# A change to a kernel

A Trainium2 kernel in raw Bass. Each change is traced through the code before it is run; then its result is given, and at the end why.

## The inputs

The reference program's inputs, by name, type and shape:

~~~text
x: float32 [2, 1024, 256]
ctx_1024: float32 [2, 77, 256]
fside_1x16xSxS2_0: float32 [1, 16, 1024, 77]
mask_BxS2_bk0: bool [2, 77]
g_xattn: float32 [4]
g_ffn: float32 [4]
L0_xattn_Wq: float32 [256, 256]
L0_xattn_bq: float32 [256]
L0_xattn_Wk: float32 [256, 256]
L0_xattn_bk: float32 [256]
L0_xattn_Wv: float32 [256, 256]
L0_xattn_bv: float32 [256]
L0_xattn_Wp: float32 [256, 256]
L0_xattn_bp: float32 [256]
L0_ffn_W_fc: float32 [1024, 256]
L0_ffn_b_fc: float32 [1024]
L0_ffn_A_fc: float32 [16, 256]
L0_ffn_B_fc: float32 [1024, 16]
L0_ffn_W_proj: float32 [256, 1024]
L0_ffn_b_proj: float32 [256]
L0_ffn_A_proj: float32 [16, 1024]
L0_ffn_B_proj: float32 [256, 16]
L1_xattn_W_a: float32 [256, 256]
L1_xattn_W_p: float32 [100, 256]
L1_xattn_V_p: float32 [1, 100]
L1_ffn_ln_g: float32 [256]
L1_ffn_ln_b: float32 [256]
L1_ffn_w_qkv_l: float32 [256, 1536]
L1_ffn_w_out_l: float32 [512, 256]
L1_ffn_null_q: float32 [256]
L1_ffn_rt_q: float32 [1, 256]
L1_ffn_rt_kv: float32 [1, 256]
L1_ffn_rms_g: float32 [256]
L1_ffn_w_q_h: float32 [256, 512]
L1_ffn_w_kv_h: float32 [256, 8, 128]
L1_ffn_null_kv: float32 [2, 8, 64]
L1_ffn_w_out_h: float32 [512, 256]
L2_xattn_w_sim: float32 [768]
L2_xattn_b_sim: float32 [1]
L2_xattn_W_qv: float32 [1024, 256]
L2_xattn_b_qv: float32 [256]
L2_ffn_wf: float32 [256, 256]
L2_ffn_uf: float32 [256, 256]
L2_ffn_bf: float32 [256]
L2_ffn_wi: float32 [256, 256]
L2_ffn_ui: float32 [256, 256]
L2_ffn_bi: float32 [256]
L2_ffn_wc: float32 [256, 256]
L2_ffn_uc: float32 [256, 256]
L2_ffn_bc: float32 [256]
L2_ffn_wo: float32 [256, 256]
L2_ffn_uo: float32 [256, 256]
L2_ffn_bo: float32 [256]
L2_ffn_in_c: float32 [256]
L3_xattn_q_w: float32 [256, 256]
L3_xattn_q_b: float32 [256]
L3_xattn_k_w: float32 [256, 256]
L3_xattn_k_b: float32 [256]
L3_xattn_v_w: float32 [256, 256]
L3_xattn_v_b: float32 [256]
L3_xattn_o_w: float32 [256, 256]
L3_xattn_o_b: float32 [256]
L3_ffn_gate_w: float32 [16, 256]
L3_ffn_w1: float32 [16, 256, 128]
L3_ffn_w3: float32 [16, 256, 128]
L3_ffn_w2: float32 [16, 128, 256]
~~~

## The kernel

This version passes the check below. Parts that the changes do not touch are left out, as marked.

~~~python
from contextlib import ExitStack
import numpy as np
import concourse.bass as bass
from concourse import mybir
F32 = mybir.dt.float32
BF16 = mybir.dt.bfloat16
U8 = mybir.dt.uint8
I32 = mybir.dt.int32
ALU = mybir.AluOpType
ACT = mybir.ActivationFunctionType
AX = mybir.AxisListType
P = 128
B, S, D = 2, 1024, 256
NT = B * S // P
HT = S // P
DC = D // P
# ... lines 17 to 21 left out
SK = {"A": SC + 1, "G": SC}
# ... lines 23 to 27 left out
HDH = H8 * DH
WINDOW = 64
HC = HDH // P
NQ, NKV = 256, 512
FETCH, SEQ_CAP = 9.0 / 8.0, 2048
NE, TOP, INTER = 16, 4, 128
# ... lines 34 to 36 left out
PACKS = {
# ... lines 38 to 53 left out
    at, out = 0, {}
# ... lines 55 to 60 left out
        self.eng, self.sem, self.base, self.k, self.i, self.per = eng, sem, 0, 0, None, 0
    def link(self, ins):
        ins.then_inc(self.sem, 1)
        self.k += 1
        if self.i is None:
            self.eng.wait_ge(self.sem, self.base + self.k)
        else:
            self.eng.wait_ge(self.sem, self.i * self.per + (self.base + self.k))
# ... lines 69 to 82 left out
        self.base, self.i, self.k = self.base + trips * self.per, None, 0
def nth(i, per, k):
    return i * per + (k + 1)
# ... lines 86 to 113 left out
    for each, count in TOTALS[name].items():
# ... lines 115 to 117 left out
def build(nc, ins, out):
    ctx = ExitStack()
    with ctx:
        def sb(name, shape, dt=F32):
            return ctx.enter_context(nc.sbuf_tensor(name, shape, dt))
        sems = {}
        def sem(name):
            if name not in sems:
                sems[name] = ctx.enter_context(nc.semaphore(name))
            return sems[name]
        x = sb("x", [P, NT, D])
        hall = sb("hall", [P, NT, D])
        work = sb("work", [P, 9216])
        stats = sb("stats", [P, NT, 6])
        mean = sb("mean", [P, NT, 1])
        rstd = sb("rstd", [P, NT, 1])
        small = sb("small", [P, 512])
# ... lines 135 to 141 stand in the diff
        big = sb("big", [P, 12288])
        dpack = sb("dpack", [P, columns(PACKS["D"])[1]])
        place, at_big, at_d = {"D": dpack}, 0, 0
# ... lines 145 to 154 left out
        packs, pk = {}, {}
# ... lines 156 to 164 left out
        ps = ctx.enter_context(nc.psum_tensor("ps", [P, 8, 512], F32))
        ident = pk["const"]["ident"]
        ones = pk["const"]["ones"]
        def carve(specs, base=work, at=0):
            views = {}
            for name, dims in specs:
                n = int(np.prod(dims))
                assert at + n <= base.shape[1], name
                v = base[:, at:at + n]
                at += n
                if len(dims) == 2:
                    v = v.rearrange("p (a b) -> p a b", a=dims[0])
                elif len(dims) == 3:
                    v = v.rearrange("p (a b c) -> p a b c", a=dims[0], b=dims[1])
                elif len(dims) == 4:
                    v = v.rearrange("p (a b c d) -> p a b c d", a=dims[0], b=dims[1], c=dims[2])
                views[name] = v
            return views
        hall_rows = nc.dram_tensor("hall_rows", (B * S, D), F32, kind="Internal").ap()
        NJ = B * S * TOP // P + NE
        expert_rows = nc.dram_tensor("expert_rows", (NJ * P, D), F32, kind="Internal").ap()
        score_rows = nc.dram_tensor("score_rows", (2 * B * HT, P), F32, kind="Internal").ap()
        hflat = hall[:, :, :].rearrange("p t d -> p (t d)")
        VBLOCKS = [(0, 0), (1, 0), (1, 1), (2, 1), (2, 2), (3, 2), (3, 3), (4, 3)]
        NVB, NCHUNK = len(VBLOCKS), 5
        SHIFT_AT = 162
# ... lines 191 to 197 left out
                nc.tensor.matmul(ps[:, bank, :], ident, pk["const"]["slots"], start=True, stop=True)
# ... lines 199 to 203 left out
        S_TILES, HPT = 4, 2
        XT_BANK, Q_BANK, PT_BANK = 6, 5, 6
        CTXK_BANK, CTXV_BANK = 4, 7
# ... lines 207 to 698 left out
            chain_dve.link(nc.vector.tensor_reduce(small[:, 300 + k:301 + k], pk["B"][("fc", "proj")[k]], AX.X, ALU.max,
                                                   apply_absolute_value=True))
        MAX_AT, QUANT_AT = 4, 5
        QCOLS = 512
# ... lines 703 to 784 left out
                    mm.then_inc(sem("y_ps"), 1)
# ... lines 786 to 798 left out
                                         bias=pk["B"]["bfc"][:, f:f + 1]).then_inc(sem("B_h_ready"), 1)
# ... lines 800 to 816 left out
                    dve.wait_ge(sem("y_ps"), nth(n, B, b) + done("B", "y_ps"))
                    finish(n + b * HT, ps[:, 5 + b, 0:D], rw["B"]["bproj"], 4, BW["tmp"][:, b, :], sem("x_new"))
# ... lines 819 to 825 left out
        CG, CN = 2, HT // 2
        CT = B * CN
        CW = carve([("xn", (2, B, D)), ("xnT", (2, DC, B * P)), ("hidT", (B * P,)), ("keys", (DC, B * SC)), ("score", (CG, B, CN, SC)),
# ... lines 829 to 885 left out
                                     start=True, stop=True).then_inc(sem("y_ps"), 1)
# ... lines 887 to 926 left out
                    act.wait_ge(sem("y_ps"), 4 * (r + 1) + done("C", "y_ps"))
# ... lines 928 to 967 left out
                link(ve.tensor_tensor(CW["step"], edge, over_s(pos[:, 2, :], SC + 1), ALU.subtract))
                link(ve.tensor_scalar(CW["step"], CW["step"], 0.0, float(WIN), ALU.max, ALU.min))
                link(ve.tensor_tensor(CW["count"], CW["step"][:, :, 1:SC + 1], CW["step"][:, :, 0:SC], ALU.subtract))
            def shifted(g):
                e = CW["e"][:, g]
                link(ve.tensor_scalar(e, CW["count"], 0.0, NEG, ALU.is_equal, ALU.mult))
# ... lines 974 to 979 left out
                link(ve.tensor_tensor(a, a, CW["count"], ALU.mult))
# ... lines 981 to 984 left out
                link(ve.tensor_tensor(e, e, CW["count"], ALU.mult))
# ... lines 986 to 992 left out
                    dve.wait_ge(sem("y_ps"), (2 * g + r) * 4 + k + B + done("C", "y_ps"))
# ... lines 994 to 1028 left out
        def sim_pe(pe):
# ... lines 1030 to 1091 left out
                mm.then_inc(sem("y_ps"), 1)
# ... lines 1093 to 1133 left out
            for i in range(2, HT):
                if i + 1 < HT:
                    weigh(i + 1)
                if i + 2 < HT:
                    turn_a(i + 2)
# ... lines 1139 to 1152 stand in the diff
                                           bass.bass_isa.ReduceOp.max).then_inc(sem("E_mall_ready"), 1)
        def sim_act(act):
# ... lines 1155 to 1185 left out
                nc.vector.tensor_scalar(EW["RT"][:, c, :], ctxT[:, c, :], w["w3"][:, c:c + 1], w["w1"][:, c:c + 1],
                                        ALU.mult, ALU.add).then_inc(sem("E_step"), 1)
# ... lines 1188 to 1229 left out
                    dve.wait_ge(sem("y_ps"), nth(i, B, b) + done("E", "y_ps"))
# ... lines 1231 to 1350 left out
                mm.then_inc(sem("y_ps"), FJ)
# ... lines 1352 to 1428 left out
                dve.wait_ge(sem("y_ps"), (s + 1) * FJ + done("F", "y_ps"))
# ... lines 1430 to 1453 left out
            update(FS - 1)
# ... lines 1455 to 1466 stand in the diff
        def over_t(v):
            return v.rearrange("p (g o) -> p g o", o=1).to_broadcast([P, NG, HT])
        SPAN = S + P
        LB = carve([("xnT", (DC, SPAN)), ("kT", (HC, SPAN)), ("v", (HT, HDH))], big)
        LW = carve([("qT", (HC, S)), ("p", (2, 4, 2 * P)), ("pT", (2, 8 * P)), ("oT", (HC, P)), ("nm", (2, 4)), ("sum", (2, 4)),
                    ("rs", (2, 4)), ("sT", (P + 1,)), ("eT", (P + 1,))])
        xn_next = sb("xn_next", [P, 2, D])
        light_xn = lambda n: xn_next[:, n % 2, :]
# ... lines 1475 to 1488 stand in the diff
        onek = sb("onek", [P, B, NKV // P])
        lane = sb("lane", [P, 1])[:, :]
        slot_idx = sb("slot_idx", [P, B, NSLOT // P], mybir.dt.uint32)
        ONE_STEP = 2.0 ** 24
        GATHERED = [hall[:, b * NSLOT // P:(b + 1) * NSLOT // P, :] for b in range(B)]
# ... lines 1494 to 1496 left out
        QC, KC = NQ // P, NKV // P
# ... lines 1498 to 1501 left out
        QGROUPS = [(c, half) for c in range(HC) for half in range(2)]
        KGROUPS = QGROUPS
        NQK = len(QGROUPS) + len(KGROUPS)
        QK_BANK = [1, 2, 3, 4, 7, 0]
# ... lines 1506 to 1511 stand in the diff
            dve.wait_ge(sem("D_in"), LOADS["D"])
            def deviations(b):
# ... lines 1514 to 1524 left out
                ve.tensor_scalar(DEV[:, 2, tiles], var, float(D), None, ALU.mult).then_inc(sem("var"), 1)
                dve.wait_ge(sem("std"), b + 1 + done("D", "std"))
                link(ve.reciprocal(DEV[:, 0:2, tiles], DEV[:, 0:2, tiles]))
            sT, eT, flow = LW["sT"][0:NR], LW["eT"][0:NR], RT["flow"][0:NR]
            group, turned, which = RT["group"][0:NR], RT["turned"][0:NR], RT["which"][0:NR]
# ... lines 1530 to 1540 left out
            def token_scores():
                for t in range(NT):
                    if t >= 2:
                        dve.wait_ge(sem("D_h_read"), 2 * (t - 1))
                    for k, rt in enumerate(("rtq", "rtkv")):
                        ve.scalar_tensor_tensor(out=LW["junk"][:, t % 2, k, :], in0=x[:, t, :], scalar=mean[:, t, :], in1=r[rt],
                                                op0=ALU.subtract, op1=ALU.mult,
                                                accum_out=s_cols[:, t + k * NT, :]).then_inc(sem("D_h_read"), 1)
            def row_scales():
                dve.wait_ge(sem("D_h_read"), 2 * NT)
                s = RT["s"].rearrange("p (k b) t -> p k (b t)", k=2)
                ve.tensor_tensor(s, s, DEV[:, 0:1, :].to_broadcast([P, 2, NT]), ALU.mult).then_inc(sem("D_h_read"), 1)
# ... lines 1553 to 1557 left out
                ve.tensor_scalar(RT["scale"], norm, float(D) ** 0.5, None, ALU.mult).then_inc(sem("D_scale"), 1)
            def selected_ones():
# ... lines 1560 to 1567 stand in the diff
                    link(ve.memset(RT["k"][:, rr * B:(rr + 1) * B], float(k)))
                link(ve.tensor_reduce(which, ident[0:NR, 0:NR].rearrange("p (g t) -> p g t", g=NG), AX.X, ALU.add))
                wide = which.rearrange("p (g o) -> p g o", o=1).to_broadcast([NR, NG, HT])
                half = group.rearrange("p (g t) -> p g t", g=NG)
# ... lines 1572 to 1582 left out
            def spell_start(i):
                if i:
                    bits = th.bitcast(I32)
# ... lines 1586 to 1591 left out
            def rounds(first, count):
                for k in range(first, first + count):
# ... lines 1594 to 1597 left out
                    link(ve.tensor_scalar(flow, eT[:, 0:P], eT[:, P:P + 1] if k % SPELL == 0 else th, 0.0, ALU.min, ALU.add,
                                          accum_out=part))
                    link(ve.transpose(turned, part.to_broadcast([NR, NR])))
                    share = ve.scalar_tensor_tensor(out=flow[:, 0:NR], in0=turned, scalar=1.0, in1=group, op0=ALU.mult, op1=ALU.mult,
                                                    accum_out=th)
# ... lines 1603 to 1606 left out
            def final_scores():
# ... lines 1608 to 1620 stand in the diff
                link(ve.memset(heads(0, 0), NEG))
                link(ve.memset(heads(0, 3 * WINDOW), NEG))
                ve.memset(heads(WINDOW, 0), NEG).then_inc(sem("D_blocked"), 1)
            def take_v(b, j):
                dve.wait_ge(sem("D_v_ps"), nth(b, NV, j))
                ve.tensor_copy(LB["v"][:, j, :], ps[:, V_BANK[j], :]).then_inc(sem("D_v_ready"), 1)
            def row_max(n, u):
                dve.wait_ge(sem("s_ps"), nth(n, 2, u) + done("D", "s_ps"))
                ve.tensor_reduce(LW["nm"][:, u, :], ps[:, 1 + 2 * u:3 + 2 * u, :].rearrange("p k (h s) -> p (k h) s", h=2),
                                 AX.X, ALU.max, negate=True).then_inc(sem("D_nm_ready"), 1)
# ... lines 1631 to 1633 left out
            def update(n):
                dve.wait_ge(sem("D_scaled"), n + 1)
                dve.wait_ge(sem("y_ps"), nth(n, 1, 0) + done("D", "y_ps"))
                ve.scalar_tensor_tensor(out=x[:, n, :], in0=ps[:, 0, 0:D], scalar=gates[:, 5:6], in1=x[:, n, :],
                                        op0=ALU.mult, op1=ALU.add).then_inc(sem("D_x_light"), 1)
            def take_next(n):
                dve.wait_ge(sem("xT_ps"), HT + n + 1 + done("D", "xT_ps"))
                for lo, hi, at in light_spans(HT + n):
                    for c in range(DC):
                        a = ve.tensor_scalar(LB["xnT"][:, c, at:at + hi - lo], light_xT_ps(HT + n)[:, c * P + lo:c * P + hi],
                                             w["lng"][:, c:c + 1], w["lnb"][:, c:c + 1], ALU.mult, ALU.add)
# ... lines 1645 to 1651 stand in the diff
                    else:
                        rounds(i // 2 * SPELL, 2)
                else:
                    rounds(i // 2 * SPELL + (2 if slot == 0 else 5), 3 if slot == 0 else 2)
            def tile(b, i):
# ... lines 1657 to 1662 stand in the diff
                if b == 0:
# ... lines 1664 to 1672 left out
            for b in range(B):
# ... lines 1674 to 1692 left out
                else:
                    for i in range(HT // 2, SPELLS):
# ... lines 1695 to 1700 stand in the diff
                row_max(b * HT, 0)
                take_v(b, NV // 2)
# ... lines 1703 to 1708 stand in the diff
                    dve.wait_ge(sem("D_sT_ps"), 2)
                    ve.tensor_copy(flat32(RT["sc"]), ps[:, 0, 0:NR]).then_inc(sem("D_sc_taken"), 1)
                    dve.wait_ge(sem("D_sc_taken"), 1)
                    selected_ones()
                for i in range(HT):
# ... lines 1714 to 1719 stand in the diff
            eT, sT = LW["eT"][0:NR], LW["sT"][0:NR]
            th, ln = (RT["col"][0:NR, j:j + 1] for j in (2, 4))
# ... lines 1722 to 1737 left out
            def take_qk(b, g):
                act.wait_ge(sem("D_k_ps"), nth(b, NQK, g))
                bank = QK_BANK[g % len(QK_BANK)]
# ... lines 1741 to 1799 left out
        def light_pool(pool):
            def share(n, u):
                pool.wait_ge(sem("rs_ready"), nth(n, 2, u) + done("D", "rs_ready"))
                for half in range(2):
                    heads = slice(2 * half, 2 * half + 2)
# ... lines 1805 to 1813 stand in the diff
            def turn_x(n):
# ... lines 1815 to 1817 left out
                if n > HT:
                    pe.wait_ge(sem("D_x_light"), n - HT)
# ... lines 1820 to 1822 left out
            def project_qk(b, g):
                if g == 0:
                    pe.wait_ge(sem("xT_ready"), b * HT + HT + done("D", "xT_ready"))
                if b and g == QK_BANK.index(0):
                    pe.wait_ge(sem("D_x_light"), b * HT)
# ... lines 1828 to 1831 left out
                bank = QK_BANK[g % len(QK_BANK)]
# ... lines 1833 to 1850 left out
                mm.then_inc(sem("D_v_ps"), 1)
# ... lines 1852 to 1882 left out
            def weigh_v(n, i, u):
# ... lines 1884 to 1886 left out
                for pair in range(2):
                    for k in range(2):
                        for j in range(2):
                            h = 2 * pair + j
                            hd = 4 * u + h
                            mm = nc.tensor.matmul(ps[j * DH:(j + 1) * DH, 7, u * D + pair * P:u * D + (pair + 1) * P],
                                                  LB["v"][:, (i + k) % HT, hd * DH:(hd + 1) * DH],
                                                  LW["pT"][:, u, (2 * h + k) * P:(2 * h + k + 1) * P], start=k == 0, stop=k == 1,
                                                  skip_group_check=True)
                mm.then_inc(sem("o_ps"), 1)
            def project(n):
                if n:
                    pe.wait_ge(sem("D_x_light"), n)
                if n < HT:
# ... lines 1901 to 1906 stand in the diff
                    mm = nc.tensor.matmul(ps[:, 0, 0:D], LW["oT"][:, c, :], w["wout"][:, c * D:(c + 1) * D],
                                          start=c == 0, stop=c == HC - 1)
                mm.then_inc(sem("y_ps"), 1)
            def tile(b, i):
# ... lines 1911 to 1919 left out
                    scores(b, i + 1, 1)
# ... lines 1921 to 1926 stand in the diff
                        turn_x(i)
                for g in range(NQK):
                    project_qk(b, g)
                if b == 0:
                    pe.wait_ge(sem("D_h_read"), 2 * NT + 1)
                    nc.tensor.transpose(ps[0:NR, 5, 0:P], flat32(RT["s"]), ident).then_inc(sem("D_sT_ps"), 1)
# ... lines 1933 to 1939 left out
                pe.wait_ge(sem("D_v_ready"), nth(b, NV, NV // 2))
                if b == 1:
                    pe.wait_ge(sem("D_sc"), 1)
                    nc.tensor.transpose(ps[:, 0, 0:NR], LW["eT"][0:NR, 0:P], ident[0:NR, 0:NR]).then_inc(sem("D_sT_ps"), 1)
                pe.wait_ge(sem("D_v_ready"), nth(b, NV, NV - 1))
                for i in range(HT):
# ... lines 1946 to 1988 stand in the diff
            pool.wait_ge(sem("G_bias_out"), 16 * HT)
# ... lines 1990 to 2019 stand in the diff
        ROWS_LANDED = [("D_rows", "D_rows_q"), ("D_rows_1", "D_rows_1")]
        def heavy_dve(dve):
            link, ve = chain_dve.link, nc.vector
# ... lines 2023 to 2039 stand in the diff
            def take_v(b):
                for k, bank in VH_BANK.items():
                    dve.wait_ge(sem("D_vh_ps"), b * KC + list(VH_BANK).index(k) + 1)
# ... lines 2043 to 2056 left out
            def weigh_sum(b, u):
# ... lines 2058 to 2064 left out
                ve.tensor_tensor(two(HWK["A"][:, u % 2, :]), two(r["nv"][:, c * P:(c + 1) * P]),
                                 pn.rearrange("p (j o) -> p j o", o=1).to_broadcast([P, 2, DH]), ALU.mult).then_inc(sem("D_soft"), 1)
# ... lines 2067 to 2076 left out
                                                 op0=ALU.mult, op1=ALU.add))
                    ve.bn_stats(stats[:, n, :], x[:, n, :]).then_inc(sem("x_new"), 1)
# ... lines 2079 to 2092 stand in the diff
                for h in range(2):
                    sel_rows(0, j, h)
# ... lines 2095 to 2115 left out
        def heavy_act(act):
# ... lines 2117 to 2151 left out
            for b in range(B):
# ... lines 2153 to 2166 left out
                    take_queries_in(1)
                    take_k(1, 0)
# ... lines 2169 to 2181 stand in the diff
                    for c in range(DC):
                        mm = nc.tensor.transpose(ps[:, c, m * P:(m + 1) * P], GATHERED[b][:, m, c * P:(c + 1) * P], ident)
                mm.then_inc(sem("D_gather_ps"), 1)
            def turn_queries(b):
                if b == 0:
                    pe.wait_ge(sem(ROWS_LANDED[b][1]), 16 * QC)
# ... lines 2188 to 2202 left out
                pe.wait_ge(sem("D_slots"), 4 * B)
# ... lines 2204 to 2243 left out
            def weigh_v(b, u):
# ... lines 2245 to 2255 left out
                for k in range(KC):
                    for j in range(2):
                        hd = 2 * c + j
                        nc.tensor.matmul(ps[j * DH:(j + 1) * DH, bank, 0:P], HB["v"][:, k, hd * DH:(hd + 1) * DH],
                                         HWK["pT"][:, u % 2, (j * KC + k) * P:(j * KC + k + 1) * P], start=k == 0, stop=False,
                                         skip_group_check=True)
                nc.tensor.matmul(ps[:, bank, 0:P], HWK["A"][:, u % 2, :], ident, start=False, stop=True,
                                 skip_group_check=True).then_inc(sem("D_oh_ps"), 1)
            def project_out(b, qc):
                pe.wait_ge(sem("D_oh"), b * NHU + (qc + 1) * HC)
# ... lines 2266 to 2269 left out
            def scatter(b, first, last):
# ... lines 2271 to 2273 left out
                for t in range(first, last):
                    if t >= 4:
                        pe.wait_ge(sem("x_new"), b * HT + t - 3 + done("D", "x_new"))
                    for j in range(QC):
# ... lines 2278 to 2285 stand in the diff
            for b in range(B):
                for c in range(1, HC):
# ... lines 2288 to 2299 left out
                pe.wait_ge(sem("D_vh"), nth(b, KC, KC - 1))
# ... lines 2301 to 2324 left out
        MW = carve([("pr", (NT, NE)), ("gt", (NT, NE)), ("eq", (NT, NE)), ("cum", (NT, NE)), ("mcs", (NT, NE)), ("nm", (NT,)),
# ... lines 2326 to 2339 left out
        SEL_PAD, MCUM = padded(HK["sel_pad"]), [padded(HK["cum0"]), padded(HK["cum1"])]
# ... lines 2341 to 2356 left out
        XT_B, GU_B, AT_B, YT_B, LOGIT_B, RANK_B, COUNT_B, INV_B = (0, 1), (2, 3), (4, 5), (6, 7), 3, 5, 6, 7
# ... lines 2358 to 2540 left out
            loose(ve.scalar_tensor_tensor(out=MW["slot"][:, late], in0=eq[:, late], scalar=float(P), in1=ranks[:, late], op0=ALU.mult, op1=ALU.add))
            link(ve.scalar_tensor_tensor(out=MW["slot"][:, early], in0=half(off[:, 0:NE]), scalar=float(P), in1=ranks[:, early], op0=ALU.mult, op1=ALU.add))
            link(ve.scalar_tensor_tensor(out=MW["slot"], in0=MW["slot"], scalar=1.0, in1=MSEL, op0=ALU.add, op1=ALU.mult))
# ... lines 2544 to 2602 left out
                        link(ve.tensor_tensor(eq, MW["slot"], per_t(c16[:, 0, :]), ALU.is_equal))
# ... lines 2604 to 2647 left out
            pool.wait_ge(sem("rows_out"), 64)
# ... lines 2649 to 2685 left out
                             ).then_inc(sem("rows_out"), 16)
# ... lines 2687 to 2695 left out
        chain_dve = None
# ... lines 2697 to 2704 left out
            sp.dma_start(packs["const"][:, :], ins["const"]).then_inc(sem("const_in"), 16)
# ... lines 2706 to 2743 left out
        def _(pool):
            nonlocal chain_pool
            chain_pool = Chain(pool, sem("B_quant"))
            heads16_pool(pool, "A")
# ... lines 2748 to 2755 stand in the diff
            moe_pool(pool)
# ... lines 2757 to 2776 left out
        def _(pe):
            heads16_pe(pe, "A")
# ... lines 2779 to 2785 stand in the diff
            heads16_pe(pe, "G")
            moe_pe(pe)
        @block.vector
        def _(dve):
            nonlocal chain_dve
            chain_dve = Chain(dve, sem("dve_chain"))
# ... lines 2792 to 2801 left out
            norm_dve(dve, "C")
# ... lines 2803 to 2809 stand in the diff
            dve.wait_ge(sem("x_new"), NT + done("E", "x_new"))
# ... lines 2811 to 2820 left out
def kernel(**inputs):
# ... lines 2822 to 2881 left out
    ins = {k[3:]: nc.dram_tensor(k, a.shape, mybir.dt.from_np(a.dtype), kind="ExternalInput").ap()
# ... lines 2883 to 2886 left out
~~~

## The check

Each version is built for the chip and then run in the instruction-level simulator with its race detector on. The run must end, and the outputs must be finite and agree with the reference within bounds. A version can fail by a data race, a semaphore race, a deadlock, NaN or inf, wrong values, a read of memory that it has not written, or a refusal by the build. The simulator fills memory that was never written with NaN and refuses most reads of bytes that still belong to an earlier tile. The race detector takes semaphore waits and drains, with what follows from them, as order. Queue order serves between TensorE's matmuls and transposes, except in the row-tile case below; on another engine it does not order a compute instruction's write after an earlier compute instruction's read, whatever the distance. It also counts as data races, when nothing orders them, two engines on one PSUM bank and 32-partition quadrant, reads included; two matmuls from different row tiles of one tiling mode into one bank and quadrant; and two Pool instructions in which different Q7 cores both read or both write the same 16 partitions, the cores being counted from each operand's start partition. A wait on an engine's compute instruction covers its earlier compute instructions. Most reads of SBUF or PSUM bytes last written under another tensor's name are refused, padding included.

## Change 1, to the kernel above

~~~diff
--- before.py
+++ after.py
@@ -135,7 +135,7 @@
         gates = sb("gates", [P, 8])
         ctxT = sb("ctxT", [P, DC, B * SC])
         ctxN = sb("ctxN", [SC, B, D])
-        route = sb("route", [P, 640])
+        route = sb("route", [P, 900])
         mask8 = sb("mask8", [SC, B], U8)
         maskall8 = sb("maskall8", [P, B * SC], U8)
         mask_add = sb("mask_add", [P, B, SC])
@@ -1139,14 +1139,6 @@
                 for b in range(B):
                     from_weighed(i, b)
                     from_x(i, b)
-        def heavy_pool(pool):
-            pool.wait_ge(sem("rows_out"), 32)
-            for b in range(B):
-                pool.wait_ge(sem("D_slots"), 4 * b + 1)
-                for m in range(NSLOT // P):
-                    nc.gpsimd.indirect_dma_start(out=GATHERED[b][:, m, :], out_offset=None, in_=hall_rows[:, :],
-                                                 in_offset=bass.IndirectOffsetOnAxis(ap=slot_idx[:, b, m:m + 1], axis=0)
-                                                 ).then_inc(sem(ROWS_LANDED[b][m >= KC]), 16)
         def sim_pool(pool):
             pool.wait_ge(sem("E_step"), 3)
             nc.gpsimd.partition_all_reduce(EW["m"][:, 1, :], EW["m"][:, 0, :], P,
@@ -1455,12 +1447,14 @@
         NG = 2 * B
         NR = NG * HT
         PAD = HT // 2
-        RT = carve([("s", (NG, HT)), ("u", (NG, HT)), ("sc", (NG, HT)), ("n", (NG, HT)), ("sure", (NG, HT)), ("pos", (NG, HT)), ("one", (NG, HT)),
-                    ("tie_pad", (NG, PAD + HT)), ("sel_pad", (NG, PAD + HT)), ("gm", (NG,)), ("k", (NG,)), ("gstar", (NG,)),
+        RT = carve([("s", (NG, HT)), ("u", (NG, HT)), ("sc", (NG, HT)), ("pos", (NG, HT)), ("one", (NG, HT)), ("sel", (NG, HT)),
+                    ("mark_pad", (2 * NG, PAD + HT)), ("cum0", (2 * NG, PAD + HT)), ("cum1", (2 * NG, PAD + HT)), ("pre", (2 * NG, HT)),
+                    ("k", (NG,)), ("left", (NG,)), ("found", (NG, 2)),
                     ("ssq", (NT,)), ("scale", (NT,)), ("oneq", (NT,)), ("unsel", (NT,)),
-                    ("flow", (P,)), ("group", (NR,)), ("turned", (NR,)), ("which", (NG,)), ("col", (6,))], route)
-        RT["tie"], RT["sel"] = (RT[k][:, :, PAD:PAD + HT] for k in ("tie_pad", "sel_pad"))
-        CUM = [RT["flow"][:, j * NG * (PAD + HT):(j + 1) * NG * (PAD + HT)].rearrange("p (g t) -> p g t", g=NG) for j in range(2)]
+                    ("flow", (P,)), ("group", (NR,)), ("turned", (NR,)), ("which", (NG,)), ("col", (6,)),
+                    ("above", (NR,)), ("need", (1,)), ("count", (1,)), ("rung", (1,)), ("pair", (2,)), ("bits", (2,)), ("field", (6,))], route)
+        RT["tie"], RT["sure"] = RT["mark_pad"][:, 0:NG, PAD:PAD + HT], RT["mark_pad"][:, NG:2 * NG, PAD:PAD + HT]
+        CUM = [RT["cum0"], RT["cum1"]]
         s_cols = RT["s"].rearrange("p g (t o) -> p (g t) o", o=1)
         pos_cols = RT["pos"].rearrange("p g (t o) -> p (g t) o", o=1)
         flat32 = lambda v: v.rearrange("p g t -> p (g t)")
@@ -1475,14 +1469,22 @@
         light_xT_ps = lambda n: ps[:, 5 + n % 2 if n < HT else 0, 0:DC * P]
         light_spans = lambda n: [(0, X_AT, X_AT + S)][n % HT:1] + [(0, P, X_AT + n % HT * P)]
         LW["junk"] = LW["p"].rearrange("p (j c) h n -> p j c (h n)", c=1)[:, :, 0, 0:2 * D].rearrange("p j (k n) -> p j k n", k=2)
-        RROW = [big[:, 0:S], big[:, S:2 * S], dpack[:, 0:S], dpack[:, S:2 * S]]
-        RJUNK = dpack[:, 2 * S:3 * S]
+        LB_END = DC * SPAN + HC * SPAN + HT * HDH
+        QUAD = P // NG
+        SCORES = big[:, LB_END:LB_END + S]
+        COUNTED = hflat[:, 0:S]
+        SEARCH_BITS, SEARCH_STEP = 30, 5
+        SEARCHES = SEARCH_BITS // SEARCH_STEP
+        ROUTE_BANK, PRE_AT, COLS_AT = 0, D, D + 2 * NR
         negrow = small[0:1, 320:320 + WINDOW]
         DEV = small[:, 400:400 + 3 * NT].rearrange("p (k n) -> p k n", k=3)
         NSLOT = NKV + NQ
         HB = carve([("sel", (B, HT, NSLOT // 2)), ("xqT", (DC, NQ)), ("xkT", (DC, NKV)), ("kT", (HC, NKV)),
                     ("v", (NKV // P, HDH))], big)
-        SEL16 = HB["sel"].bitcast(mybir.dt.float16)
+        SEL_HOME = [[(dpack, t) for t in range(HT)], [(big, t) for t in range(6)] + [(big[:, LB_END:], t) for t in range(2)]]
+        def sel16(b, t):
+            base, k = SEL_HOME[b][t]
+            return base[:, k * (NSLOT // 2):(k + 1) * (NSLOT // 2)].bitcast(mybir.dt.float16)
         slots16 = sb("slots16", [P, NKV], mybir.dt.float16)[:, :]
         token16 = sb("token16", [P, NT, 2], mybir.dt.float16)
         tokens = sb("tokens", [P, B, 2, NQ // P])
@@ -1506,6 +1508,7 @@
         V_BANK = [0, 7, 6, 5, 0, 7, 6, 5]
         NV = HT
         X_AT = P // 2
+        PREFIX_TILE, COLUMNS_TILE = HT + 3, (HT + 5, HT + 7)
         def light_dve(dve, update_local):
             link, ve = chain_dve.link, nc.vector
             w, r = pk["D"], rw["D"]
@@ -1560,8 +1563,7 @@
                 link(ve.tensor_scalar(RT["one"], RT["sc"], -1.0, 1.0, ALU.mult, ALU.add))
                 link(ve.tensor_tensor(RT["one"], RT["one"], RT["sc"], ALU.add))
                 link(ve.tensor_scalar(RT["oneq"], flat32(RT["one"])[:, 0:NT], gates[:, 5:6], None, ALU.mult))
-                link(ve.memset(RT["tie_pad"], 0.0))
-                link(ve.memset(RT["sel_pad"], 0.0))
+                link(ve.memset(RT["mark_pad"], 0.0))
             def route_setup():
                 level0 = [float(np.log(np.float32(S)) - np.log(np.float32(k))) for k in keff]
                 for rr, k in enumerate((NQ, NKV)):
@@ -1608,13 +1610,108 @@
                 dve.wait_ge(sem("D_ln"), 1)
                 link(ve.tensor_tensor(level, c, ln, ALU.add))
                 ve.tensor_scalar(eT[:, 0:P], sT[:, 0:P], level, 0.0, ALU.subtract, ALU.min).then_inc(sem("D_y_shift"), 1)
-            def ranks(first, count):
-                if first == 0:
-                    dve.wait_ge(sem("D_row"), 64)
-                for k in range(first, first + count):
-                    g, t = divmod(k, HT)
-                    link(ve.tensor_scalar(RJUNK, RROW[g], RT["sc"][:, g, t:t + 1], 0.0, ALU.is_gt, ALU.add,
-                                          accum_out=RT["n"][:, g, t:t + 1]))
+            cand, low = (RT["bits"][:, j:j + 1] for j in range(2))
+            field = RT["field"].bitcast(I32)
+            def search_setup():
+                link(ve.tensor_reduce(lane, pk["const"]["before"], AX.X, ALU.add))
+                link(ve.tensor_scalar(lane, lane, -1.0, float(P - 1), ALU.mult, ALU.add))
+                link(ve.tensor_copy(low.bitcast(I32), lane))
+                for r in range(SEARCHES):
+                    link(ve.tensor_scalar(field[:, r:r + 1], low.bitcast(I32), QUAD - 1, SEARCH_BITS - (r + 1) * SEARCH_STEP,
+                                          ALU.bitwise_and, ALU.logical_shift_left))
+                link(ve.memset(RT["above"], 1.0))
+                link(ve.memset(RT["above"][:, 0:1], 0.0))
+                link(ve.memset(RT["need"][0:B * QUAD], float(NQ)))
+                link(ve.memset(RT["need"][B * QUAD:P], float(NKV)))
+                link(ve.memset(low, 0.0))
+                link(ve.tensor_copy(cand, RT["field"][:, 0:1]))
+            def search(r):
+                if r == 0:
+                    dve.wait_ge(sem("D_row"), 16 * NG)
+                turned_, step = RT["turned"], RT["rung"]
+                link(ve.tensor_scalar(COUNTED, SCORES, cand, 0.0, ALU.is_ge, ALU.add, accum_out=RT["count"]))
+                link(ve.transpose(turned_, RT["count"].to_broadcast([P, NR])))
+                link(ve.scalar_tensor_tensor(out=RT["group"], in0=turned_, scalar=RT["need"], in1=RT["above"], op0=ALU.is_ge, op1=ALU.mult,
+                                             accum_out=step))
+                link(ve.tensor_scalar(RT["pair"][:, 0:1].bitcast(I32), step, float(2 ** (SEARCH_BITS - (r + 1) * SEARCH_STEP)), None, ALU.mult))
+                link(ve.tensor_tensor(low.bitcast(I32), low.bitcast(I32), RT["pair"][:, 0:1].bitcast(I32), ALU.bitwise_or))
+                if r + 1 < SEARCHES:
+                    link(ve.tensor_tensor(cand.bitcast(I32), low.bitcast(I32), field[:, r + 1:r + 2], ALU.bitwise_or))
+            def search_end():
+                link(ve.tensor_scalar(COUNTED, SCORES, low, 0.0, ALU.is_gt, ALU.add, accum_out=RT["pair"][:, 1:2]))
+                link(ve.tensor_copy(RT["pair"][:, 0:1], low))
+                for g in range(NG):
+                    link(ve.tensor_copy(RT["found"][0:QUAD, g, :], RT["pair"][g * QUAD:(g + 1) * QUAD, :]))
+                for q in range(1, NG):
+                    link(ve.tensor_copy(RT["found"][q * QUAD:(q + 1) * QUAD, :, :], RT["found"][0:QUAD, :, :]))
+            def mark():
+                least = RT["found"][:, :, 0:1].to_broadcast([P, NG, HT])
+                link(ve.tensor_tensor(RT["tie"], RT["sc"], least, ALU.is_equal))
+                link(ve.tensor_tensor(RT["sure"], RT["sc"], least, ALU.is_gt))
+                link(ve.tensor_tensor(RT["left"], RT["k"], RT["found"][:, :, 1], ALU.subtract))
+                link(ve.memset(CUM[0][:, :, 0:PAD], 0.0))
+                link(ve.memset(CUM[1][:, :, 0:PAD], 0.0))
+                x0 = RT["mark_pad"]
+                for j, d in enumerate((1, 2, 4)):
+                    out_ = CUM[j % 2]
+                    a = ve.tensor_tensor(out_[:, :, PAD:], x0[:, :, PAD:], x0[:, :, PAD - d:PAD + HT - d], ALU.add)
+                    if d == 4:
+                        a.then_inc(sem("D_marked"), 1)
+                    else:
+                        link(a)
+                    x0 = out_
+            def take_prefix():
+                dve.wait_ge(sem("D_prefix"), 1)
+                ve.tensor_copy(RT["pre"].rearrange("p g t -> p (g t)"),
+                               ps[:, ROUTE_BANK, PRE_AT:PRE_AT + 2 * NR]).then_inc(sem("D_prefix_taken"), 1)
+            def places():
+                dve.wait_ge(sem("D_prefix_taken"), 1)
+                pre_tie, pre_sure, left = RT["pre"][:, 0:NG], RT["pre"][:, NG:2 * NG], over_t(RT["left"])
+                link(ve.tensor_tensor(RT["u"], pre_tie, left, ALU.is_lt))
+                link(ve.tensor_tensor(RT["u"], RT["u"], RT["tie"], ALU.mult))
+                link(ve.tensor_tensor(RT["sel"], RT["u"], RT["sure"], ALU.add))
+                link(ve.tensor_tensor(RT["u"], pre_tie, left, ALU.min))
+                link(ve.tensor_tensor(RT["u"], RT["u"], pre_sure, ALU.add))
+                link(ve.scalar_tensor_tensor(out=RT["pos"], in0=RT["u"], scalar=1.0, in1=RT["sel"], op0=ALU.add, op1=ALU.mult))
+                link(ve.tensor_scalar(RT["pos"], RT["pos"], -1.0, None, ALU.add))
+            def token_pairs():
+                link(ve.tensor_copy(slots16, pk["const"]["slots"]))
+                link(ve.tensor_scalar(token16[:, :, 0], pk["const"]["slots"][:, 0:NT], float(P), lane, ALU.mult, ALU.add))
+                ve.tensor_scalar(token16[:, :, 1], flat32(RT["one"])[:, NT:2 * NT], -1.0, ONE_STEP, ALU.add,
+                                 ALU.mult).then_inc(sem("D_tokens"), 1)
+            def onehots(b, first, last):
+                for t in range(first, last):
+                    for k, lo, hi in ((1, 0, NKV), (0, NKV, NSLOT)):
+                        ve.tensor_scalar(sel16(b, t)[:, lo:hi], slots16[:, 0:hi - lo], pos_cols[:, b * HT + t + k * NT, :], None,
+                                         ALU.is_equal).then_inc(sem("D_onehot"), 1)
+            def take_columns(b):
+                dve.wait_ge(sem("D_columns"), b + 1)
+                at = COLS_AT + b * 2 * (NSLOT // P)
+                pairs = ps[:, ROUTE_BANK, at:at + 2 * (NSLOT // P)].rearrange("p (m k) -> p m k", k=2)
+                ve.tensor_copy(slot_idx[:, b, :], pairs[:, :, 0]).then_inc(sem("D_slots"), 1)
+                ve.tensor_scalar(onek[:, b, :], pairs[:, 0:KC, 1], 1.0 / ONE_STEP, 1.0, ALU.mult, ALU.add).then_inc(sem("D_slots"), 1)
+                for h in range(2):
+                    ve.tensor_scalar(tokens[:, b, h, :], pairs[:, KC:, 0], -float(b * S + h * 512), None, ALU.add).then_inc(sem("D_slots"), 1)
+            def choose(i, slot):
+                step = 2 * i + slot
+                if step < SEARCHES - 1:
+                    search(step + 1)
+                elif step == SEARCHES - 1:
+                    search_end()
+                elif step == SEARCHES:
+                    mark()
+                elif step == SEARCHES + 1:
+                    token_pairs()
+                elif step == SEARCHES + 2:
+                    places()
+                    onehots(0, 0, 2)
+                elif step == SEARCHES + 3:
+                    onehots(0, 2, 5)
+                elif step == SEARCHES + 4:
+                    onehots(0, 5, HT)
+                elif step < 2 * HT - 1:
+                    first = 2 * (step - SEARCHES - 5)
+                    onehots(1, first, first + 2)
             def blocked_windows(b):
                 heads = lambda p0, lo: ps[p0:p0 + WINDOW, 1:5, :].rearrange("p k (h n) -> p (k h) n", h=2)[:, :, lo:lo + WINDOW]
                 dve.wait_ge(sem("D_k_ready"), nth(b, NQK, NQK - 1))
@@ -1645,7 +1742,7 @@
                 a.then_inc(sem("xT_ready"), 1)
             def between(b, i, slot):
                 if b:
-                    ranks(4 * i + 2 * slot, 2)
+                    choose(i, slot)
                 elif i % 2 == 0:
                     if slot == 0:
                         spell_start(i // 2)
@@ -1657,6 +1754,10 @@
                 n, more = b * HT + i, i + 1 < HT
                 if b == 0 and i:
                     take_next(n - 1)
+                if n == PREFIX_TILE + 1:
+                    take_prefix()
+                if n == COLUMNS_TILE[0] + 1:
+                    take_columns(0)
                 weigh_sum(n, 1)
                 if more:
                     row_max(n + 1, 0)
@@ -1695,6 +1796,7 @@
                         spell_start(i)
                         rounds(i * SPELL, SPELL)
                     final_scores()
+                    search_setup()
                 blocked_windows(b)
                 for j in range(NV // 2):
                     take_v(b, j)
@@ -1703,6 +1805,8 @@
                 row_max(b * HT, 1)
                 take_v(b, NV // 2 + 1)
                 weigh_sum(b * HT, 0)
+                if b:
+                    search(0)
                 take_v(b, NV - 2)
                 take_v(b, NV - 1)
                 if b == 1:
@@ -1714,6 +1818,8 @@
                     tile(b, i)
                 if b == 0:
                     take_next(HT - 1)
+                else:
+                    take_columns(1)
                 update(b * HT + HT - 1)
         def light_act(act):
             w = pk["D"]
@@ -1805,9 +1911,26 @@
                     nc.gpsimd.tensor_tensor(LW["p"][:, u, heads, :], LW["p"][:, u, heads, :],
                                             LW["rs"][:, u, heads].rearrange("p (h o) -> p h o", o=1).to_broadcast([P, 2, 2 * P]),
                                             ALU.mult).then_inc(sem("pn_ready"), 1)
+            def gather(b, m):
+                nc.gpsimd.indirect_dma_start(out=GATHERED[b][:, m, :], out_offset=None, in_=hall_rows[:, :],
+                                             in_offset=bass.IndirectOffsetOnAxis(ap=slot_idx[:, b, m:m + 1], axis=0)
+                                             ).then_inc(sem(ROWS_LANDED[b][m >= KC]), 16)
+            pool_slots = lambda b: pool.wait_ge(sem("D_slots"), 4 * b + 1)
             for n in range(NT):
                 share(n, 0)
+                if n == NT - 1:
+                    gather(0, 2)
                 share(n, 1)
+                if n == NT - 2:
+                    pool.wait_ge(sem("rows_out"), 32)
+                    pool_slots(0)
+                    gather(0, 0)
+                    gather(0, 1)
+            for m in range(3, NSLOT // P):
+                gather(0, m)
+            pool_slots(1)
+            for m in range(NSLOT // P):
+                gather(1, m)
         def light_pe(pe):
             w = pk["D"]
             pe.wait_ge(sem("D_in"), LOADS["D"])
@@ -1901,6 +2024,11 @@
                     pe.wait_ge(sem("xT_ready"), HT + n + 1 + done("D", "xT_ready"))
                 if n == HT:
                     pe.wait_ge(sem("D_sc_taken"), 1)
+                if n == PREFIX_TILE:
+                    pe.wait_ge(sem("D_prefix_taken"), 1)
+                for b in range(B):
+                    if n == COLUMNS_TILE[b]:
+                        pe.wait_ge(sem("D_slots"), 4 * (b + 1))
                 for c in range(HC):
                     if c % 2 == 0:
                         pe.wait_ge(sem("on_ready"), nth(n, 2, c // 2) + done("D", "on_ready"))
@@ -1921,6 +2049,29 @@
                 weigh_v(n, i, 0)
                 if b == 0:
                     turn_x(HT + i)
+                if n == PREFIX_TILE:
+                    pe.wait_ge(sem("D_x_light"), n)
+                    prefix()
+                for k in range(B):
+                    if n == COLUMNS_TILE[k]:
+                        pe.wait_ge(sem("D_x_light"), n)
+                        slot_columns(k)
+            def prefix():
+                pe.wait_ge(sem("D_marked"), 1)
+                out_ = ps[:, ROUTE_BANK, PRE_AT:PRE_AT + 2 * NR].rearrange("p (g t) -> p g t", g=2 * NG)
+                nc.tensor.matmul(out_, pk["const"]["before"], RT["mark_pad"][:, :, PAD:PAD + HT], start=True, stop=False,
+                                 skip_group_check=True)
+                nc.tensor.matmul(out_[:, :, 1:HT], ones, CUM[0][:, :, PAD:PAD + HT - 1], start=False, stop=True,
+                                 skip_group_check=True).then_inc(sem("D_prefix"), 1)
+            def slot_columns(b):
+                pe.wait_ge(sem("D_tokens"), 1)
+                at = COLS_AT + b * 2 * (NSLOT // P)
+                for t in range(HT):
+                    pe.wait_ge(sem("D_onehot"), nth(b, 2 * HT, 2 * t + 1))
+                    for m in range(NSLOT // P):
+                        mm = nc.tensor.matmul(ps[:, ROUTE_BANK, at + 2 * m:at + 2 * m + 2], sel16(b, t)[:, m * P:(m + 1) * P],
+                                              token16[:, b * HT + t, :], start=t == 0 and m == 0, stop=t == HT - 1, skip_group_check=True)
+                mm.then_inc(sem("D_columns"), 1)
             for b in range(B):
                 if b == 0:
                     for i in range(HT):
@@ -1946,43 +2097,6 @@
                     tile(b, i)
                 weigh_v(b * HT + HT - 1, HT - 1, 1)
                 project(b * HT + HT - 1)
-        def route_dve(dve):
-            link, ve = chain_dve.link, nc.vector
-            k_t = over_t(RT["k"])
-            def running(v):
-                x0 = v
-                for j, d in enumerate((1, 2, 4)):
-                    out_ = CUM[j % 2]
-                    link(ve.tensor_tensor(out_[:, :, PAD:], x0[:, :, PAD:], x0[:, :, PAD - d:PAD + HT - d], ALU.add))
-                    x0 = out_
-                return x0
-            link(ve.memset(CUM[0][:, :, 0:PAD], 0.0))
-            link(ve.memset(CUM[1][:, :, 0:PAD], 0.0))
-            link(ve.tensor_tensor(RT["tie"], RT["n"], k_t, ALU.is_lt))
-            link(ve.tensor_tensor(RT["tie"], RT["tie"], RT["n"], ALU.mult))
-            ve.tensor_reduce(RT["gm"], RT["tie"], AX.X, ALU.max).then_inc(sem("D_gm"), 1)
-            link(ve.tensor_copy(slots16, pk["const"]["slots"]))
-            dve.wait_ge(sem("D_gstar"), 1)
-            link(ve.tensor_tensor(RT["tie"], RT["n"], over_t(RT["gstar"]), ALU.is_equal))
-            running(RT["tie_pad"])
-            dve.sem_inc(sem("D_marked"), 1)
-            link(ve.tensor_tensor(RT["sure"], RT["n"], over_t(RT["gstar"]), ALU.is_lt))
-            link(ve.tensor_reduce(lane, pk["const"]["before"], AX.X, ALU.add))
-            link(ve.tensor_scalar(lane, lane, -1.0, float(P - 1), ALU.mult, ALU.add))
-            dve.wait_ge(sem("D_prefix"), 1)
-            pre = lambda bank: ps[:, bank, 0:NR].rearrange("p (g t) -> p g t", g=NG)
-            link(ve.tensor_tensor(RT["u"], pre(1), over_t(RT["gstar"]), ALU.add))
-            link(ve.tensor_tensor(RT["u"], RT["u"], k_t, ALU.is_lt))
-            link(ve.tensor_tensor(RT["u"], RT["u"], RT["tie"], ALU.mult))
-            link(ve.tensor_tensor(RT["sel"], RT["u"], RT["sure"], ALU.add))
-            running(RT["sel_pad"])
-            dve.sem_inc(sem("D_marked"), 1)
-            link(ve.tensor_scalar(RT["unsel"].rearrange("p (b t) -> p b t", b=B), RT["sel"][:, 0:B], -1.0, 1.0, ALU.mult, ALU.add))
-            link(ve.tensor_scalar(token16[:, :, 0], pk["const"]["slots"][:, 0:NT], float(P), lane, ALU.mult, ALU.add))
-            link(ve.tensor_scalar(token16[:, :, 1], flat32(RT["one"])[:, NT:2 * NT], -1.0, ONE_STEP, ALU.add, ALU.mult))
-            dve.wait_ge(sem("D_prefix"), 2)
-            link(ve.scalar_tensor_tensor(out=RT["pos"], in0=pre(2), scalar=1.0, in1=RT["sel"], op0=ALU.add, op1=ALU.mult))
-            link(ve.tensor_scalar(RT["pos"], RT["pos"], -1.0, None, ALU.add))
         def route_pool(pool):
             gp = nc.gpsimd
             pool.wait_ge(sem("D_scale"), 1)
@@ -1990,30 +2104,15 @@
             for n in range(NT):
                 gp.tensor_scalar(hall[:, n, :], x[:, n, :], mean[:, n, :], RT["scale"][:, n:n + 1], ALU.subtract, ALU.mult
                                  ).then_inc(sem("D_scaled"), 1)
-        def route_top_pool(pool):
-            gp = nc.gpsimd
-            pool.wait_ge(sem("D_gm"), 1)
-            gp.partition_all_reduce(RT["gstar"], RT["gm"], P, bass.bass_isa.ReduceOp.max).then_inc(sem("D_gstar"), 1)
-        def route_pe(pe):
-            def prefix(v, bank):
-                out_ = ps[:, bank, 0:NR].rearrange("p (g t) -> p g t", g=NG)
-                nc.tensor.matmul(out_, pk["const"]["before"], v, start=True, stop=False, skip_group_check=True)
-                nc.tensor.matmul(out_[:, :, 1:HT], ones, CUM[0][:, :, PAD:PAD + HT - 1], start=False, stop=True,
-                                 skip_group_check=True).then_inc(sem("D_prefix"), 1)
-            pe.wait_ge(sem("D_marked"), 1)
-            prefix(RT["tie"], 1)
-            pe.wait_ge(sem("D_marked"), 2)
-            prefix(RT["sel"], 2)
         def route_sp(sp):
+            sp.wait_ge(sem("D_scaled"), NT)
+            sp.dma_start(hall_rows.rearrange("(t p) d -> p t d", p=P), hall[:, :, :]).then_inc(sem("rows_out"), 16)
             sp.wait_ge(sem("D_sc"), 1)
             sp.dma_start(score_rows, LW["eT"][0:NR, 0:P]).then_inc(sem("rows_out"), 16)
-            sp.wait_ge(sem("rows_out"), 16)
-            sp.wait_ge(sem("D_v_ps"), NV * B)
+            sp.wait_ge(sem("rows_out"), 32)
             for g in range(NG):
-                sp.dma_start(RROW[g], score_rows[g * HT:(g + 1) * HT].rearrange("r n -> (r n)").partition_broadcast(P)
-                             ).then_inc(sem("D_row"), 16)
-            sp.wait_ge(sem("D_scaled"), NT)
-            sp.dma_start(hall_rows.rearrange("(t p) d -> p t d", p=P), hall[:, :, :]).then_inc(sem("rows_out"), 16)
+                sp.dma_start(SCORES[g * QUAD:(g + 1) * QUAD, :],
+                             score_rows[g * HT:(g + 1) * HT].rearrange("r n -> (r n)").partition_broadcast(QUAD)).then_inc(sem("D_row"), 16)
         HUNITS = [(qc, c) for qc in range(QC) for c in range(HC)]
         NHU = len(HUNITS)
         KH_BANK, VH_BANK = (3, 0, 1, 2), {2: 3, 3: 2, 0: 6, 1: 7}
@@ -2023,17 +2122,6 @@
             r = rw["D"]
             slots = pk["const"]["slots"]
             two = lambda v: v.rearrange("p (j e) -> p j e", j=2)
-            def onehot(b, t):
-                for k, lo, hi in ((1, 0, NKV), (0, NKV, NSLOT)):
-                    ve.tensor_scalar(SEL16[:, b, t, lo:hi], slots16[:, 0:hi - lo], pos_cols[:, b * HT + t + k * NT, :], None,
-                                     ALU.is_equal).then_inc(sem("D_onehot"), 1)
-            def take_columns(b):
-                dve.wait_ge(sem("D_columns"), b + 1)
-                pairs = ps[:, 4 + b, 0:2 * (NSLOT // P)].rearrange("p (m k) -> p m k", k=2)
-                ve.tensor_copy(slot_idx[:, b, :], pairs[:, :, 0]).then_inc(sem("D_slots"), 1)
-                ve.tensor_scalar(onek[:, b, :], pairs[:, 0:KC, 1], 1.0 / ONE_STEP, 1.0, ALU.mult, ALU.add).then_inc(sem("D_slots"), 1)
-                for h in range(2):
-                    ve.tensor_scalar(tokens[:, b, h, :], pairs[:, KC:, 0], -float(b * S + h * 512), None, ALU.add).then_inc(sem("D_slots"), 1)
             def sel_rows(b, j, h):
                 ve.tensor_scalar(HWK["selT"][:, j, h * 512:(h + 1) * 512], slots, tokens[:, b, h, j:j + 1], None,
                                  ALU.is_equal).then_inc(sem("D_selT"), 1)
@@ -2079,14 +2167,7 @@
             def null_rows(n):
                 link(ve.scalar_tensor_tensor(out=x[:, n, :], in0=HWK["gnull"], scalar=RT["unsel"][:, n:n + 1], in1=x[:, n, :],
                                              op0=ALU.mult, op1=ALU.add))
-            for t in range(HT):
-                onehot(0, t)
-            onehot(1, 0)
-            onehot(1, 1)
-            take_columns(0)
-            for t in range(2, HT):
-                onehot(1, t)
-            take_columns(1)
+            link(ve.tensor_scalar(RT["unsel"].rearrange("p (b t) -> p b t", b=B), RT["sel"][:, 0:B], -1.0, 1.0, ALU.mult, ALU.add))
             link(ve.tensor_scalar(HWK["gnull"], r["nullq"], gates[:, 5:6], None, ALU.mult))
             dve.wait_ge(sem("D_slots"), 4 * B)
             for j in range(QC):
@@ -2169,13 +2250,6 @@
                 take_routed(b, 1)
         def heavy_pe(pe):
             w = pk["D"]
-            def slot_columns(b):
-                for t in range(HT):
-                    pe.wait_ge(sem("D_onehot"), nth(b, 2 * HT, 2 * t + 1))
-                    for m in range(NSLOT // P):
-                        mm = nc.tensor.matmul(ps[:, 4 + b, 2 * m:2 * m + 2], SEL16[:, b, t, m * P:(m + 1) * P], token16[:, b * HT + t, :],
-                                              start=t == 0 and m == 0, stop=t == HT - 1, skip_group_check=True)
-                mm.then_inc(sem("D_columns"), 1)
             def turn_keys(b):
                 pe.wait_ge(sem(ROWS_LANDED[b][0]), 16 * (NSLOT // P if b else KC))
                 for m in range(KC):
@@ -2278,8 +2352,6 @@
                         mm = nc.tensor.matmul(ps[:, 4 + t % 4, 0:D], HWK["selT"][:, j, t * P:(t + 1) * P], HWK["routed"][:, j, :],
                                               start=j == 0, stop=j == QC - 1)
                     mm.then_inc(sem("D_scat_ps"), 1)
-            slot_columns(0)
-            slot_columns(1)
             turn_keys(0)
             project_k(0, 0)
             turn_queries(0)
@@ -2748,8 +2820,6 @@
             mask_bias_pool(pool)
             route_pool(pool)
             light_pool(pool)
-            route_top_pool(pool)
-            heavy_pool(pool)
             sim_pool(pool)
             moe_const_pool(pool)
             heads16_pool(pool, "G")
@@ -2779,7 +2849,6 @@
             ffn_pe(pe)
             local_pe(pe)
             light_pe(pe)
-            route_pe(pe)
             heavy_pe(pe)
             sim_pe(pe)
             rnn_pe(pe)
@@ -2803,7 +2872,6 @@
             update_local = local_dve(dve)
             light_dve(dve, update_local)
             dve.wait_ge(sem("D_x_light"), NT)
-            route_dve(dve)
             heavy_dve(dve)
             dve.wait_ge(sem("x_new"), NT + done("D", "x_new"))
             sim_dve(dve)
~~~

### Trace

1. Hunks in order.
- `route` grows from 640 to 900 columns.
- The old `heavy_pool` goes.
- `RT` is recarved: `mark_pad`, `cum0`, `cum1`, `pre`, `found`, search scalars.
- `RROW` and `RJUNK` give way to `SCORES` (tail of `big`), `COUNTED` (`hflat`), `ROUTE_BANK` 0 and `SEL_HOME` (`dpack`, `big`).
- `PREFIX_TILE` = 11 and `COLUMNS_TILE` = (13, 15).
- `selected_ones` zeroes `mark_pad`.
- `ranks` becomes a bit search plus `mark`, `places`, `onehots`, run from `between`.
- DVE tiles 12 and 14 and the tail take PSUM results. `search_setup` and `search(0)` are placed.
- `light_pool` issues the gathers.
- `light_pe` gains `prefix` and `slot_columns`, and `project` gains waits.
- `route_dve`, `route_top_pool` and `route_pe` go. `route_sp` is reordered.
- `heavy_dve` loses its one-hots, and `heavy_pe` loses its `slot_columns` calls.
- Call sites are dropped.

2. Does the new `RT` fit, and are the search values right? NG=4, HT=8, NR=32, PAD=4. Six [4,8] views take 192, the three padded views 3·96=288, `pre` 64, k/left/found 16, four NT views 64, flow 128, group and turned 64, which 4, col 6, above 32, and the small fields 13. The total is 871, under 900. Growth is 1040 bytes per partition.

3. Search arithmetic. `final_scores` takes a minimum with 0 before the exponential, so scores lie in (0,1], and their bits stay below 2^30. Round 0 candidates are j<<25, at most 0x3E000000, so none is a NaN. The transpose puts each 32-partition quadrant's counts along the free axis, and `above` excludes j=0, so `step` is the largest passing j. Step times 2^25 is at most 31·2^25, exact in fp32. The last round shifts by 0. `found` copies start at partitions 0, 32, 64 and 96 with one input each, so the two-input quadrant hazard in the Trainium skill's VectorE page does not arise. Every write here is linked. This holds.

4. Is `SCORES` free? With DH=64 and H8=8 (two heads per 128 partitions, HC=4, consistent with `HDH`), `LB_END` = 2304+4608+4096 = 11008, ending at 12032 of 12288. It lies past `LB`. The rows come from four DMAs, and `search(0)` waits `D_row` at 64. `COUNTED` overwrites `hall` tiles 0 to 3; SP issues the `D_row` DMAs only after `rows_out` reaches 32, when both the `hall` store and the score store have landed. That order is closed.

5. Schedule. `search(1..5)` are steps 0 to 4, `search_end` step 5 (n=10), `mark` step 6 (n=11, slot 0), tokens step 7, `places` step 8 (n=12). `onehots(0)` end at step 10 (n=13, slot 0), and `onehots(1)` take steps 11 to 14 with first = 0, 2, 4, 6, ending at n=15, slot 0. PE waits `D_marked` in tile 11, `D_onehot` 16 in tile 13 and 32 in tile 15. `take_prefix` is in tile 12 before `places`; `take_columns(0)` is in tile 14 and `take_columns(1)` before `update(15)`. `project(11)`, `project(13)` and `project(15)` wait for those reads, and the matching updates follow them on DVE. No cycle shows in the printed lines; the full tile bodies are left out.

6. Bank 0 during these tiles. `prefix` uses columns 256 to 319, and the slot columns use 320 to 343. PE first waits `D_x_light` at n, so `update(n-1)` has read the bank. The next `project` waits for `D_prefix_taken`, or for `D_slots` 4 or 8. `start` clears only written bits over the bank, as the Trainium skill's PSUM page states, so other columns' data survive, and no other group is open. These accesses are ordered.

7. One-hot homes. b=0 uses `dpack` columns 0 to 3071, after `take_v(1, NV - 1)` has waited for PE's last v projection; whether `wout` lies above is in left-out lines, though the old `RROW` and `RJUNK` overwrote the same 3072. b=1 uses `big` 0 to 2303, the `xnT` area, whose readers are finished, and 11008 to 11775, where `SCORES` was last read by a linked `search_end`. Nothing collides there.

8. Gathers. `gather(0, 0)` follows `pool_slots(0)`, which waits `D_slots` ≥ 1 after all searches on DVE, so `COUNTED` in `hall` is finished. b=1 writes tiles 6 to 11 after `D_slots` ≥ 5. The index writes precede both.

9. What did the removed `slot_columns(0)` wait supply at the head of `heavy_pe`? Previously PE waited on `D_onehot`, incremented by `heavy_dve`, which came after `dve.wait_ge(sem("D_x_light"), NT)`. PE therefore started heavy work with `update(15)` complete. Now the first call is `turn_keys(0)`, whose only wait is `pe.wait_ge(sem(ROWS_LANDED[b][0]), 16 * (NSLOT // P if b else KC))`, that is `D_rows` ≥ 64.

10. What stands behind those 64? They come from `gather(0, 0..3)`. Gathers 0 and 1 follow `share(14,1)`; gather 2 follows `share(15,0)`; gather 3 follows `share(15,1)`. The last needs `rs_ready` for n=15, u=1, a softmax step before `weigh_v(15,1)` and `project(15)`. `pool_slots(1)` comes only afterwards, for b=1. No gather of b=0 depends on `D_x_light` 16.

11. What does `turn_keys(0)` write? `nc.tensor.transpose(ps[:, c, m * P:(m + 1) * P], ...)` with c = 0, 1 and m = 0..3: bank 0, columns 0 to 511, on all partitions, and bank 1. On DVE, `update(15)` reads `ps[:, 0, 0:D]` after waiting for the last `y_ps`, which `project(15)` raises. PE's next printed work after `project(15)` is this transpose. `project(15)`'s wait for `D_slots` 8 covers `take_columns(1)`, which DVE runs before `update(15)`, so it does not cover the update. The read and the overwrite are unordered: both the bytes 0 to 255 and the bank with its quadrants.

12. Could an unseen wait close it? The end of `light_pe`, the start of `heavy_pe`, all of `turn_keys` and the call list are printed; the lines between belong, as printed, to helper definitions. The DVE wait for `D_x_light` NT constrains only DVE.

13. Weighing. The search, PSUM groups and reused SBUF hold up on the printed lines. The first expected failure is a race in PSUM bank 0 between `turn_keys(0)` on PE and `update(15)` on DVE, because the removed one-hot wait was what ordered them. The detector goes by order, so luck with gather latency would not hide it. Wrong values are possible on some schedules but rank behind. Forecast: data race.

Verdict before the run: it fails with a data race (chance of passing: 10 in 100).

### Result

The version failed with a data race.

~~~text
PsumBankConflict: PSUM bank conflict (core 0): DVE READ(ps) and the earlier PE WRITE(ps) both use PSUM bank 0, partitions 0-31, and nothing orders them: the earlier instruction is PE instruction #2187 and engine DVE is only synchronized with PE instructions through #2180.
Prior Instruction I-5912 :  PE Matmult out=[dt.float32@ps_set+384:[[4096, 128], [1, 128]]] in=[dt.float32@pack_const_set:[[904, 128], [1, 128]], dt.float32@hall_set+768:[[4096, 128], [1, 128]]] start_tensor_calc=True stop_tensor_calc=True is_transpose=True tile_size=(128, 128) tile_position=(0, 0) 
Current Instruction I-12443 : DVE TensorScalarPtr wait:S[y_ps]>=64 out=[dt.float32@x_set+3840:[[4096, 128], [1, 256]]] in=[dt.float32@ps_set:[[4096, 128], [1, 256]], dt.float32@gates_set+5:[[8, 128], [1, 1]], dt.float32@x_set+3840:[[4096, 128], [1, 256]]] op0=AluOpType.mult reverse0=False op1=AluOpType.add reverse1=False apply_transpose=False is_tensor_scalar_addr=False is_scalar_tensor_tensor=True is_tensor_tensor_scan=False negate_second_output=False  update:S[D_x_light]++1
~~~

## Trying a fix

Steps 9 to 11 found this fault. I-12443 is `update(15)` on DVE (`y_ps` >= 64, `ps[:, 0, 0:D]`, `x_set+3840`); I-5912, PE #2187, is `turn_keys(0)` with c = 0, m = 3 (`ps_set+384`, `hall_set+768`). DVE knows PE only through #2180. PE needs `D_x_light` at `NT` first.

~~~diff
--- before.py
+++ after.py
@@ -2353,4 +2353,5 @@
                                               start=j == 0, stop=j == QC - 1)
                     mm.then_inc(sem("D_scat_ps"), 1)
+            pe.wait_ge(sem("D_x_light"), NT)
             turn_keys(0)
             project_k(0, 0)
~~~

`update(15)` raises `D_x_light` to 16, so the wait puts its read of bank 0 before every transpose of `turn_keys(0)` and all later PE work. The update needs only `project(15)`, already issued on PE, and DVE needs nothing from `heavy_pe` before it, so no cycle arises. No count changes. The remaining risk is a second race in the left-out heavy helpers, over the new homes in `big` or `dpack`; the printed lines show none. Chance of passing: 80 in 100.

The patched version passed the check.

The patched version passed, so every new home in `big` and `dpack` came through the check; it was not run on a chip. The wait cures the fault: all PE work of `heavy_pe` now follows `update(15)`. The forecast says that the update "needs only `project(15)`", but `update(n)` also has `dve.wait_ge(sem("D_scaled"), n + 1)`.

## Why change 1 failed

The check allows two engines one PSUM bank and quadrant only in order, and the Trainium skill's PSUM page says that such overlap raises a collision error and spoils reads. Before the change, PE's waits on `D_marked` and `D_onehot` stood behind `dve.wait_ge(sem("D_x_light"), NT)`. The transposes also overwrite columns that the update reads, so on a chip it could read wrong values on an unlucky schedule; not run there.

The trace in hindsight. Steps 9 to 11 decided it. Two details are wrong. Step 13 credits the order to the one-hot wait alone, though `route_pe`'s `D_marked` waits and the old gathers' `D_slots` also stood behind `dve.wait_ge(sem("D_x_light"), NT)`, and after the change none of the three orders the pair. Step 11's "bytes 0 to 255" are fp32 columns 0 to 255, which are bytes 0 to 1023.

Step 3's score range rests partly on left-out lines between the minimum and the stored scores, and step 7 leaves the place of `wout` open. Step 5 left a possible cycle open in unprinted tile bodies. The run reached `update(15)`, and the patched version passes, which settles that doubt and the `wout` one for the simulator. The wrong values mentioned in step 13 spring from this same race, and the patched version orders the pair.

To carry over. When work that fed a later phase's first semaphore wait moves earlier, list what that wait also ordered by way of its producer's queue, and check the phase's first accesses, those to PSUM banks included, against another engine's last accesses to the same bytes or to the same bank and quadrant.
